# A change to a kernel

A Trainium2 kernel in raw Bass. Each change is traced through the code before it is run; then its result is given, and at the end why.

## The inputs

From the reference program:

~~~python
kernel_name = 'mk_seq_preln_d1_jaxref_r4_edf942'
_drawn_inputs = setup_inputs
def setup_inputs(seed: int=0):
    np.random.seed(seed)
    _w = jnp.asarray
    def _L0_attn_setup():
        import jax, jax.numpy as jnp
        import numpy as np
        import math
        B, S, D = (8, 512, 256)
        def _trunc_normal(key, shape, fan_in, fan_out):
            std = math.sqrt(2.0 / (fan_in + fan_out))
            return jax.random.truncated_normal(key, -3.0, 3.0, shape, jnp.float32) * std
        key = jax.random.key(seed)
        kx, kq, kk, kv, ko = jax.random.split(key, 5)
        return {'in_features': jax.random.normal(kx, (B, S, D), jnp.float32), 'Wq': _trunc_normal(kq, (D, D), D, D), 'Wk': _trunc_normal(kk, (D, D), D, D), 'Wv': _trunc_normal(kv, (D, D), D, D), 'Wo': _trunc_normal(ko, (D, D), D, D)}
    _L0_attn_in = _L0_attn_setup()
    def _L0_ffn_setup():
        import jax, jax.numpy as jnp
        import numpy as np
        E = 8
        D = 256
        H = 512
        TOP_K = 2
        key = jax.random.key(seed)
        k_x, k_g, k_w1, k_w2 = jax.random.split(key, 4)
        B, S = (4, 512)
        inp = {'input': jax.random.normal(k_x, (B, S, D), dtype=jnp.float32), 'Wg': jax.random.normal(k_g, (D, E), dtype=jnp.float32) * 0.02, 'W1': jax.random.normal(k_w1, (E, D, H), dtype=jnp.float32) * 0.02, 'b1': jnp.zeros((E, H), dtype=jnp.float32), 'W2': jax.random.normal(k_w2, (E, H, D), dtype=jnp.float32) * 0.02, 'b2': jnp.zeros((E, D), dtype=jnp.float32)}
        return inp
    _L0_ffn_in = _L0_ffn_setup()
    _d = {'L0_attn_in_features': _L0_attn_in['in_features'], 'L0_attn_Wq': _L0_attn_in['Wq'], 'L0_attn_Wk': _L0_attn_in['Wk'], 'L0_attn_Wv': _L0_attn_in['Wv'], 'L0_attn_Wo': _L0_attn_in['Wo'], 'L0_ffn_Wg': _L0_ffn_in['Wg'], 'L0_ffn_W1': _L0_ffn_in['W1'], 'L0_ffn_b1': _L0_ffn_in['b1'], 'L0_ffn_W2': _L0_ffn_in['W2'], 'L0_ffn_b2': _L0_ffn_in['b2']}
    _x0 = _d['L0_attn_in_features']
    _d['L0_attn_in_features'] = jax.random.normal(jax.random.fold_in(jax.random.key(seed), 1), (1, 4096, 256), dtype=_x0.dtype)
    del _x0
    return _d
def setup_inputs(seed=0):
    import zlib
    import numpy as np
    out = dict(_drawn_inputs(seed))
    spreads = {'L0_ffn_b1': (0.0, 0.365), 'L0_ffn_b2': (0.0, 0.1)}
    factors = {}
    for name, (base, spread) in spreads.items():
        noise = np.random.default_rng([zlib.crc32(name.encode()), seed]).standard_normal(out[name].shape)
        drawn = base * np.exp(spread * noise) if base else spread * noise
        out[name] = jnp.asarray(drawn.astype(out[name].dtype))
    for name, factor in factors.items():
        out[name] = (out[name] * factor).astype(out[name].dtype)
    return out
~~~

## The kernel

This version passes the check below. Parts that the changes do not touch are left out, as marked.

~~~python
from contextlib import ExitStack
import numpy as np
import concourse.bass as bass
from concourse import mybir
F32, F32R, I32, U32 = (mybir.dt.float32, mybir.dt.float32r, mybir.dt.int32, mybir.dt.uint32)
ALU, ACT, AX = mybir.AluOpType, mybir.ActivationFunctionType, mybir.AxisListType
BF16 = mybir.dt.bfloat16
P = 128
S, D, E, H = 4096, 256, 8, 512
DC, HC = D // P, H // P
NT = S // P
NP2 = NT // 2
SCALE = 1.0 / float(np.sqrt(D))
EPS = 1e-5
LOW = -3.0e38
REGION = S + P
ZERO_TILE = E * REGION
ROW = D + 4
C_TOK, C_E1, C_GD, C_G2 = D, D + 1, D + 2, D + 3
E_BITS = E.bit_length() - 1
FU = 8
FT = 2 * S // P + E - 1
TAB = 12
NA = 40
RA = NA // FU
assert NA <= 4 * (TAB + 1) - (E - 1) and NA % FU == 0
FR = FT // FU
REST = FT - FR * FU
FTP = (FR + 1) * FU
SPARE = FTP - 2 * S // P
OUT_ROWS = S + (1 + SPARE) * P
VW, VL, WW = D + E + 2, D + E, D + 2 * E
ORDER = (0, 1, 2) + tuple(range(NP2 - 1, 2, -1))
BIG = ORDER.index(NP2 - 1)
SEQ = (0, 1, 2, NP2 - 1) + tuple(range(3, NP2 - 1))
AT = {p: j for j, p in enumerate(SEQ)}
LEAD, SUB_AHEAD, EXP_AHEAD, LOW_AHEAD = 5, 3, 2, 1
SLOTS = 21
RING = SLOTS * 4 * P
UNITS = [(b, i) for b in ORDER for i in range(b + 1)]
PLACE = [k for k, b in enumerate(ORDER) for _ in range(b + 1)]
NU = len(UNITS)
def first(k):
    return PLACE.index(k)
def last(k):
    return first(k) + ORDER[k]
def pair_of(u):
    b, i = UNITS[u]
    return b if i == 0 else i - 1
def steps_of_units():
    products = []
    for u in range(NU):
        k = PLACE[u]
        if k <= BIG:
            products.append(max(last(k) + LEAD, products[-1] + 1 if products else 0))
        else:
            products.append(products[-1] + 1)
    scores = list(range(NU))
    for u in reversed(range(last(BIG) + 1, NU)):
        k = PLACE[u]
        scores[u] = products[first(k)] - LEAD - 1 - (last(k) - u)
        if u + 1 < NU:
            scores[u] = min(scores[u], scores[u + 1] - 1)
    assert all(a < b for a, b in zip(scores, scores[1:]))
    return scores, products
SC_STEP, PV_STEP = steps_of_units()
STEPS = PV_STEP[-1] + 1
# ... lines 68 to 76 stand in the diff
L_STEP = [s + 1 for s in OUT_STEP]
# ... lines 78 to 84 stand in the diff
        slot.append(k)
        held.append(holder[k])
        holder[k], free[k] = u, PV_STEP[u]
    return slot, held, holder
SLOT, HELD, LAST_IN = ring_slots()
def products_until(byte0, byte1):
    size = 4 * 4 * P
    return max(LAST_IN[k] + 1 for k in range(byte0 // size, min((byte1 - 1) // size, SLOTS - 1) + 1))
W_LAST = [max(u for u in range(NU) if pair_of(u) // 2 == e) for e in range(E)]
W_ORDER = sorted(range(E), key=lambda e: W_LAST[e])
W1_STEP = [max(SC_STEP[W_LAST[e]], V_STEP[-1]) + 1 for e in W_ORDER]
W2_LOAD = [PV_STEP[W_LAST[e]] + 1 for e in W_ORDER]
W1_WAIT, W2_WAIT = 3, 4
W2_STEP = [s + W2_WAIT for s in W2_LOAD]
EARLY_W2 = E - 2
assert W1_STEP[-1] + W1_WAIT < END and W2_STEP[EARLY_W2 - 1] + 1 < END and R_STEP[-1] < END
LOAD_STEP = SC_STEP[-1] + 2
ROWS_STEP = STEPS - 4
CHOOSE_TURN, MASK_TURN, STATS_TURN, SCALE_TURN, RANK_TURN, NORM_TURN, SLOTS_TURN, SCATTER_TURN = 3, 2, 4, 4, 6, 7, 8, 9
TAB_TURN, TAB_PS_TURN, TAB_COPY_TURN = 9, 14, 15
def moe_block(nc, x, wq, wk, wv, wo, wg, w1, b1, w2, b2, out):
    xg = nc.dram_tensor("xg_rows", (ZERO_TILE + SPARE * P, ROW), F32, kind="Internal").ap()
    x_tiles = x[0].rearrange("(n p) d -> p n d", p=P)
    out_tiles = out.rearrange("(n p) d -> p n d", p=P)
    es = ExitStack()
    with es:
        def sb(name, shape, dt=F32, stack=es):
            return stack.enter_context(nc.sbuf_tensor(name, shape, dt))
        def sem(name):
            return es.enter_context(nc.semaphore(name))
        ident = sb("ident", [P, P])
        ones_e = sb("ones_e", [P, E])
        upper = sb("upper", [P, P], BF16)
        ones_h = sb("ones_h", [P, P], BF16)
        base_row = sb("base_row", [P, 2, E], BF16)
        causal = sb("causal", [P, P])
        half_neg = sb("half_neg", [P, 2])
        one_zero = sb("one_zero", [P, 2])
        iota_e = sb("iota_e", [P, E])
        tok_ids = sb("tok_ids", [P, NT], I32)
        wg_sb = sb("wg_sb", [P, DC, E])
        wg_c = sb("wg_c", [P, DC, E])
        wog = sb("wog", [P, DC, E])
        x_logit = sb("x_logit", [P, NT, E])
        logit = sb("logit", [P, 2, 2, E])
        pad_row = sb("pad_row", [P, ROW])
        tile_e = sb("tile_e", [P, FTP])
        tab_i = sb("tab_i", [P, 2, FTP], I32)
        tab_words = sb("tab_words", [P, FR + 1], I32)
        word_of = sb("word_of", [P, FR + 1], BF16)
        cnt = sb("cnt", [P, 4, E])
        full = sb("full", [P, 2, E])
        done = sb("done", [P, E + 1])
        past = sb("past", [P, 2, E])
        tab_c = sb("tab_c", [P, 4])
        tab_cb = sb("tab_cb", [P, 1], BF16)
        cnt_i = sb("cnt_i", [P, E], I32)
# ... lines 142 to 146 left out
        mv = sb("mv", [P, NP2, 2, 2])
        x_var = sb("x_var", [P, NP2, 2])
        x_rstd = sb("x_rstd", [P, NP2, 2])
        x_std = sb("x_std", [P, NP2, 2])
        x_bias = sb("x_bias", [P, NP2, 2])
# ... lines 152 to 183 left out
            ring_all = sb("ring", [P, RING + 4 * (WW - D)], F32, under)
        ring_lo_all = A("ring_lo", [P, RING + 4 * (WW - D)], F32R)
        ring, ring_lo = (r[:, 0:RING].rearrange("p (k n) -> p k n", n=4 * P) for r in (ring_all, ring_lo_all))
        p_hi = A("p_hi", [P, 2, 4 * P], F32R)
        max_all = A("max_all", [P, 2 * P])
        wb_0 = (SLOTS - 2) * 4 * P
# ... lines 190 to 219 left out
        ps = es.enter_context(nc.psum_tensor("ps", [P, 8, 512], F32))
        ps_s, ps_m, ps_o = ps[:, 0:2, :], ps[:, 2, :], ps[:, 3:5, 0:VW]
        ps_x, ps_v, ps_r = ps[:, 5, :], ps[:, 6:8, 0:WW], ps[:, 7, :]
# ... lines 223 to 232 left out
        x_loaded = [sem(f"x_loaded{j}") for j in range(NP2)]
        x_stats1, x_stats, x_eps, x_scaled, x_normed = map(
            sem, ("x_stats1", "x_stats", "x_eps", "x_scaled", "x_normed"))
        xt_ps, xt_hi_done, xt_done = map(sem, ("xt_ps", "xt_hi_done", "xt_done"))
        v_ps, v_hi_done, v_done = map(sem, ("v_ps", "v_hi_done", "v_done"))
        q_ps, q_hi_done, q_done = map(sem, ("q_ps", "q_hi_done", "q_done"))
        scores_ps, scores_saved, masked, max_chain, block_max_done = map(
            sem, ("scores_ps", "scores_saved", "masked", "max_chain", "block_max_done"))
# ... lines 241 to 268 left out
        def at_step(steps, s):
            return [n for n, at_s in enumerate(steps) if at_s == s]
# ... lines 271 to 299 left out
        def _(sp):
# ... lines 301 to 313 left out
            def load_w1(e):
                sp.wait_ge(scores_ps, W_LAST[e] + 1)
                sp.wait_ge(v_ps, NP2)
# ... lines 317 to 331 left out
            for j in range(2, NP2):
# ... lines 333 to 335 left out
            for s in range(END):
                for k in at_step(OUT_STEP, s):
                    store_x1(k)
                for n in at_step(W1_STEP, s):
                    load_w1(W_ORDER[n])
                for n in at_step(W2_LOAD, s):
                    load_w2(W_ORDER[n])
                if s == LOAD_STEP:
                    sp.wait_ge(scores_ps, NU)
                    sp.wait_ge(max_t_ps, NP2)
# ... lines 346 to 357 left out
                for k in at_step(R_STEP, s):
                    if k + 2 < NP2:
# ... lines 360 to 363 left out
            store_x1(NP2 - 1)
            for k in range(2):
                sp.wait_ge(x1_stored[k], 16 * NP2 // 2)
# ... lines 367 to 394 left out
        def _(pe):
# ... lines 396 to 404 left out
            x_bank, r_bank = [None], [None]
            def take(bank, free_at):
                if bank[0] is not None:
                    pe.wait_ge(*bank[0])
                bank[0] = free_at
            def transpose_x(j, dst):
                pe.wait_ge(x_normed, j + 1)
                for c in range(DC):
                    for a in range(2):
                        ins = nc.tensor.transpose(dst[:, c * 2 * P + a * P:c * 2 * P + (a + 1) * P],
                                                  x_at(j)[:, a, c * P:(c + 1) * P], ident[:])
                ins.then_inc(xt_ps, 1)
            def values(j):
                p = SEQ[j]
                pe.wait_ge(xt_done, j + 1)
                if j > 0:
                    pe.wait_ge(v_done, j)
                take(r_bank, (v_done, j + 1))
# ... lines 423 to 428 left out
            def queries(k):
                j = AT[ORDER[k]]
                pe.wait_ge(xt_done, j + 1)
                take(x_bank, (q_done, k + 1))
                for m in range(DC):
                    col = slice(m * P, (m + 1) * P)
                    ins = three(ps_x[:, m * 2 * P:(m + 1) * 2 * P],
# ... lines 436 to 438 left out
            def scores(u):
# ... lines 440 to 442 left out
                if k <= BIG:
                    pe.wait_ge(xt_done, AT[pair_of(u)] + 1)
# ... lines 445 to 454 left out
            def transpose_rows(t, u, early):
                pe.wait_ge(xf_loaded[u], 16 * (t // FU + 1) if isinstance(t, int) else 16 * early)
                if isinstance(t, int) and t == 0:
                    pe.wait_ge(max_all_done, NP2)
# ... lines 459 to 476 left out
            def weigh_values(u):
                (b, i), k = UNITS[u], PLACE[u]
                if k <= BIG:
# ... lines 480 to 498 left out
            def rank(b):
                pe.wait_ge(hot_ready, b + 1)
                take(r_bank, (slots_ready, b + 1))
# ... lines 502 to 504 left out
                nc.tensor.matmul(ps_rank, ones_h[:], flat(cums), start=False, stop=True).then_inc(rank_ps, 1)
            def count_rows(b):
                pe.wait_ge(hot_ready, b + 1)
                take(r_bank, None)
                nc.tensor.matmul(ps_count, ones_h[:], base_row[:, 0], start=True, stop=False)
                nc.tensor.matmul(ps_count, ones_h[:], cums[:, 1], start=False, stop=False)
                nc.tensor.matmul(ps_count, ones_h[:], mask[:, 1], start=False, stop=True).then_inc(counts_ps, 1)
            def spread_tables(n):
                pe.wait_ge(tab_c_ready, n + 1)
                take(r_bank, (tab_ready, n + 1))
                for k in range(3):
                    nc.tensor.transpose(ps_tab[:, k], tab_c[:, k:k + 1].to_broadcast([P, P]), ident[:])
                nc.tensor.matmul(ps_word, tab_cb[:].to_broadcast([P, P]), word_of[:], start=True, stop=True
                                 ).then_inc(tab_ps, 1)
            pe.wait_ge(consts_ready, 1)
            pe.wait_ge(wqk_loaded, 32)
            for ic in range(DC):
                for oc in range(DC):
                    ins = nc.tensor.matmul(ps_a[:, ic * D:(ic + 1) * D], raw[:, 0, oc, ic * P:(ic + 1) * P],
                                           raw[:, 1, oc, :], start=(oc == 0), stop=(oc == DC - 1))
            ins.then_inc(wstage_ps, 1)
            pe.wait_ge(wg_loaded, 16)
            for c in range(DC):
                ins = nc.tensor.matmul(ps_mean[:, 0:E], mean_of, wg_sb[:, c], start=c == 0, stop=c == DC - 1)
            ins.then_inc(wg_mean_ps, 1)
            pe.wait_ge(wvo_loaded, 32)
            for oc in range(DC):
                for cc in range(DC):
                    ins = nc.tensor.transpose(ps_wot[:, oc * D + cc * P:oc * D + (cc + 1) * P],
                                              raw[:, 3, cc, oc * P:(oc + 1) * P], ident[:])
            ins.then_inc(wstage_ps, 1)
            pe.wait_ge(wg_c_ready, 1)
            for oc in range(DC):
                for cc in range(DC):
                    ins = nc.tensor.matmul(ps_wog[:, oc * E:(oc + 1) * E], raw[:, 3, cc, oc * P:(oc + 1) * P],
                                           wg_c[:, cc], start=(cc == 0), stop=(cc == DC - 1))
            ins.then_inc(wog_ps, 1)
            transpose_x(0, ps_x)
            transpose_x(1, ps_r)
            pe.wait_ge(wstage_sb, 2)
            for dc in range(DC):
                for oc in range(DC):
                    ins = nc.tensor.matmul(ps_b[:, dc * D:(dc + 1) * D], raw[:, 2, oc, dc * P:(dc + 1) * P],
                                           wot[:, oc, :], start=(oc == 0), stop=(oc == DC - 1))
            pe.wait_ge(wog_ready, 1)
            for dc in range(DC):
                for oc in range(DC):
                    ins = nc.tensor.matmul(ps_wbg[:, dc * E:(dc + 1) * E], raw[:, 2, oc, dc * P:(dc + 1) * P],
                                           wog[:, oc], start=(oc == 0), stop=(oc == DC - 1))
            ins.then_inc(wstage_ps, 1)
            x_bank[0], r_bank[0] = (xt_done, 1), (xt_done, 2)
            queries(0)
            pe.wait_ge(wstage_sb, 3)
            values(0)
            queries(1)
            for s in range(END):
                for p in at_step(V_STEP, s):
# ... lines 562 to 570 stand in the diff
                    rank(b)
                if s == COPY_STEP:
                    spread_tables(0)
                if s in SC_AT:
                    scores(SC_AT[s])
                for k in at_step(MAX_STEP, s):
# ... lines 577 to 582 stand in the diff
                    transpose_rows(0, 0, 1)
                if s == ROWS_STEP + 2:
                    transpose_rows(1, 1, 1)
            def up(t, u, e):
                pe.wait_ge(fx_done, t + 1)
                if not (isinstance(t, int) and t < 2):
                    pe.wait_ge(h_done, t - 1)
                w = lambda m, c: m[:, c, bass.ds(e, 1), :].rearrange("p a n -> p (a n)")
                three(ps[:, u % 2, :], [((fx_hi[:, u % 2, c], fx_lo[:, u % 2, c]), (w(w1_hi, c), w(w1_lo, c)))
                                        for c in range(DC)]).then_inc(h_ps, 1)
            def down(t, u, e):
                pe.wait_ge(ht_done, t + 1)
                if not (isinstance(t, int) and t < 2):
                    pe.wait_ge(y_biased, t - 1)
                w = lambda m, c: m[:, bass.ds(e, 1), c * D:(c + 1) * D].rearrange("p a n -> p (a n)")
                three(f_y[:, u % 2], [((ht_hi[:, u % 2, c], ht_lo[:, u % 2, c]), (w(w2_hi, c), w(w2_lo, c)))
                                              for c in range(HC)]).then_inc(y_ps, 1)
            def transpose_h(t, u):
                pe.wait_ge(h_done, t + 1)
                if not (isinstance(t, int) and t < 2):
                    pe.wait_ge(ht_done, t - 1)
                for c in range(HC):
                    ins = nc.tensor.transpose(f_h[:, u % 2, c * P:(c + 1) * P], h_sb[:, u % 2, c * P:(c + 1) * P], ident[:])
                ins.then_inc(ht_ps, 1)
            pe.wait_ge(scores_saved, NU)
            pe.wait_ge(w1_done, E)
            def turn(t, u, r):
                up(t, u, expert(words, u))
                if not (isinstance(t, int) and t in (0, FT - 1)):
                    transpose_rows(t + 1, (u + 1) % FU, r + 1 if u < FU - 1 else r + 2)
                if isinstance(t, int) and t == RANK_TURN:
                    count_rows(NP2 - 1)
                    rank(NP2 - 1)
                if isinstance(t, int) and t == TAB_PS_TURN:
                    spread_tables(1)
                if not (isinstance(t, int) and t < 2):
                    if isinstance(t, int) and t == 2:
                        pe.wait_ge(w2_done, E)
                        pe.wait_ge(logit_ready, NP2)
                    down(t - 2, (u - 2) % FU, expert(words, u - 2))
                transpose_h(t, u)
            regs = word_registers(pe)
            load_word(pe, regs, 0)
            pe.reg_mov(regs[0], regs[1])
            words = next_words(pe, regs)
            load_word(pe, regs, 1)
            for u in range(FU):
                turn(u, u, 0)
            words = next_words(pe, regs)
            for u in range(FU):
                turn(FU + u, u, 1)
                if u == FU // 2:
                    load_word(pe, regs, 2)
            with pe.Fori(2, RA - 1) as r:
                words = next_words(pe, regs)
                for u in range(FU):
                    turn(r * FU + u, u, r)
# ... lines 640 to 654 left out
        def _(act):
            copy = nc.scalar.copy
            def normalise(j):
                act.wait_ge(x_scaled, j + 1)
                for a in range(2):
                    ins = nc.scalar.activation(x_at(j)[:, a], x_at(j)[:, a], ACT.Identity, bias=x_bias[:, j, a:a + 1],
                                               scale=x_rstd[:, j, a:a + 1])
                ins.then_inc(x_normed, 1)
            def xt_high(j, src):
                act.wait_ge(xt_ps, j + 1)
                copy(xt_hi[:, :, toks(j)], to3(src, 2 * P)).then_inc(xt_hi_done, 1)
# ... lines 666 to 671 left out
            def q_high(k):
                act.wait_ge(q_ps, k + 1)
                copy(q_hi[:, k % 2], to3(ps_x, 2 * P)).then_inc(q_hi_done, 1)
            def save_scores(u):
                act.wait_ge(scores_ps, u + 1)
                if HELD[u] is not None:
# ... lines 678 to 689 left out
                if u >= 2:
                    act.wait_ge(pv_done, u - 1)
                copy(p_hi[:, u % 2, 0:width(u)], slot(u)).then_inc(p_hi_done, 1)
            def x2_normalise(k):
                act.wait_ge(x1_scaled, k + 1)
                for a in range(2):
                    if k >= 2:
                        act.wait_ge(scattered[2 * (k % 2) + a], 32 * (k // 2))
                    nc.scalar.activation(rows[:, 2 * (k % 2) + a, 0:D], x1[:, k % 2, a], ACT.Identity,
                                         bias=x1_bias[:, a:a + 1], scale=x1_rstd[:, a:a + 1]).then_inc(x2_ready, 1)
            def gate_exp(k):
                act.wait_ge(gap_ready, k + 1)
                act.wait_ge(x1_scaled, k + 1)
                if k > 0:
                    act.wait_ge(row_ready, k)
                for a in range(2):
                    ins = nc.scalar.activation(ex[:, a:a + 1], top_gap[:, a:a + 1], ACT.Exp, scale=x1_rstd[:, a:a + 1])
                ins.then_inc(ex_ready, 1)
            def w1_high(e):
                act.wait_ge(w1_loaded[e], 16)
                copy(w1_hi[:, :, e], w1_lo[:, :, e].bitcast(F32)).then_inc(w1_hi_done, 1)
            def fx_high(t, u):
                act.wait_ge(fx_ps, t + 1)
                if not (isinstance(t, int) and t < 2):
                    act.wait_ge(h_ps, t - 1)
                copy(fx_hi[:, u % 2].rearrange("p c n -> p (c n)"), f_x).then_inc(fx_hi_done, 1)
            def w2_high(e):
                act.wait_ge(w2_loaded[e], 16)
                copy(w2_hi[:, e, 0:HC * D], w2_lo[:, e, 0:HC * D].bitcast(F32)).then_inc(w2_hi_done, 1)
            act.dma_start(wg_sb[:], wg.rearrange("(c p) e -> p c e", p=P)).then_inc(wg_loaded, 16)
            for j in range(2):
                act.dma_start(x_at(j), x_tiles[:, 2 * SEQ[j]:2 * SEQ[j] + 2, :]).then_inc(x_loaded[j], 16)
            normalise(0)
            normalise(1)
            act.wait_ge(wstage_ps, 1)
            copy(wa_hi[:].rearrange("p c n -> p (c n)"), ps_a).then_inc(wstage_hi, 1)
            act.wait_ge(wstage_ps, 2)
            copy(wot.rearrange("p c n -> p (c n)"), ps_wot).then_inc(wstage_sb, 1)
            act.wait_ge(wog_ps, 1)
            copy(wog[:].rearrange("p c e -> p (c e)"), ps_wog).then_inc(wog_ready, 1)
            xt_high(0, ps_x)
            xt_high(1, ps_r)
            act.wait_ge(wstage_ps, 3)
            copy(wb_hi[:, :, D:VL], to3(ps_wbg, E))
            copy(wb_hi[:, :, VL:WW], wg_c[:])
            copy(wb_hi[:, :, 0:D], to3(ps_b, D)).then_inc(wstage_hi, 1)
            act.wait_ge(consts_ready, 1)
            normalise(2)
            normalise(3)
            q_high(0)
            v_high(0)
            q_high(1)
            act.wait_ge(dump_ready, 16)
            act.wait_ge(digit_ready, 4)
            copy(v_hi[:, :, VL:VW], one_zero[:, None, :].to_broadcast([P, NT, 2]))
            for s in range(END):
                for j in at_step(V_STEP, s):
# ... lines 747 to 754 stand in the diff
                if u is not None:
# ... lines 756 to 770 stand in the diff
                    w2_high(W_ORDER[n])
                if s == ROWS_STEP:
                    fx_high(0, 0)
                if s == ROWS_STEP + 2:
                    fx_high(1, 1)
            def ht_high(t, u):
                act.wait_ge(ht_ps, t + 1)
                if not (isinstance(t, int) and t < 2):
                    act.wait_ge(y_ps, t - 1)
                nc.scalar.activation(ht_hi[:, u % 2].rearrange("p c n -> p (c n)"), f_h[:, u % 2], ACT.Relu
                                     ).then_inc(ht_hi_done, 1)
            def y_gated(t, u):
                act.wait_ge(y_biased, t + 1)
                act.wait_ge(gate_ready, t + 1)
                if not (isinstance(t, int) and t < FU):
                    act.wait_ge(adds_in_order, t - FU + 2)
                nc.scalar.activation(y_sb[:, u], y_b[:, u % 2], ACT.Copy, scale=gate[:, u:u + 1]).then_inc(y_done, 1)
            def turn(t, u):
                if not (isinstance(t, int) and t in (0, FT - 1)):
                    fx_high(t + 1, (u + 1) % FU)
                if isinstance(t, int) and 0 < t < 3:
                    w2_high(W_ORDER[E - 3 + t])
                if isinstance(t, int) and t == NORM_TURN:
                    x2_normalise(NP2 - 1)
                    gate_exp(NP2 - 1)
                ht_high(t, u)
                if not (isinstance(t, int) and t < 2):
                    y_gated(t - 2, (u - 2) % FU)
            for u in range(FU):
                turn(u, u)
            for u in range(FU):
                turn(FU + u, u)
            with act.Fori(2, FR) as r:
                for u in range(FU):
                    turn(r * FU + u, u)
            for u in range(REST):
                turn(FR * FU + u, u)
            for t in (FT - 2, FT - 1):
                y_gated(t, t % FU)
        @block.vector
        def _(dve):
            V = nc.vector
            def low(dst, src, high):
                return V.tensor_tensor(dst, src, high.bitcast(F32), ALU.subtract)
            def x_statistics(j):
                dve.wait_ge(x_loaded[j], 16)
                if j > 0:
                    dve.wait_ge(x_stats, j)
                for a in range(2):
                    V.bn_stats(stat[:, a], x_at(j)[:, a]).then_inc(x_stats1, 1)
                dve.wait_ge(x_stats1, 2 * j + 2)
                apart(dve)
                for a in range(2):
                    ins = V.bn_aggr(mv[:, j, a], stat[:, a])
                ins.then_inc(x_stats, 1)
            def xt_low(j, src):
                dve.wait_ge(xt_hi_done, j + 1)
                low(xt_lo[:, :, toks(j)], to3(src, 2 * P), xt_hi[:, :, toks(j)]).then_inc(xt_done, 1)
# ... lines 829 to 832 left out
            def q_low(k):
                dve.wait_ge(q_hi_done, k + 1)
                low(q_lo[:, k % 2], to3(ps_x, 2 * P), q_hi[:, k % 2]).then_inc(q_done, 1)
# ... lines 836 to 986 left out
                link(V.tensor_reduce(tab_c[:, 3:4], past[:, 0], AX.X, ALU.add))
                V.tensor_scalar(tab_c[:, 0:1], tab_c[:, 3:4], E - 1.0, None, ALU.min)
                link(V.tensor_scalar(tab_cb[:], tab_c[:, 3:4], E - 1.0, None, ALU.min))
            def second_rows():
                link(V.tensor_tensor(past[:, 1], past[:, 0], cnt[:, 2], ALU.mult))
                link(V.tensor_reduce(tab_c[:, 3:4], past[:, 1], AX.X, ALU.add))
                link(V.scalar_tensor_tensor(tab_c[:, 2:3], done[:, 0:1], float(P), tab_c[:, 3:4], ALU.mult, ALU.add))
                link(V.tensor_tensor(tab_c[:, 1:2], tab_c[:, 2:3], iota_p[:, 1:2], ALU.add))
                link(V.tensor_tensor(past[:, 1], past[:, 0], cnt[:, 3], ALU.mult))
                link(V.tensor_reduce(tab_c[:, 3:4], past[:, 1, 0:E - 1], AX.X, ALU.add))
                V.tensor_scalar(tab_c[:, 2:3], tab_c[:, 3:4], float(NA), None, ALU.add).then_inc(tab_c_ready, 1)
            def w1_low(n):
                e = W_ORDER[n]
                dve.wait_ge(w1_hi_done, n + 1)
                low(w1_lo[:, :, e], w1_lo[:, :, e].bitcast(F32), w1_hi[:, :, e]).then_inc(w1_done, 1)
            def fx_low(t, u):
                dve.wait_ge(fx_hi_done, t + 1)
                low(fx_lo[:, u % 2].rearrange("p c n -> p (c n)"), f_x,
                    fx_hi[:, u % 2].rearrange("p c n -> p (c n)")).then_inc(fx_done, 1)
            def w2_low(n):
                e = W_ORDER[n]
                dve.wait_ge(w2_hi_done, n + 1)
                low(w2_lo[:, e, 0:HC * D], w2_lo[:, e, 0:HC * D].bitcast(F32), w2_hi[:, e, 0:HC * D]).then_inc(w2_done, 1)
            x_statistics(0)
            x_statistics(1)
            dve.wait_ge(wg_loaded, 16)
            dve.wait_ge(wg_mean_ps, 1)
            V.tensor_tensor(wg_c[:], wg_sb[:], ps_mean[:, None, 0:E].to_broadcast([P, DC, E]), ALU.subtract
                            ).then_inc(wg_c_ready, 1)
            x_statistics(2)
            x_statistics(3)
            dve.wait_ge(wstage_hi, 1)
            low(wa_lo[:].rearrange("p c n -> p (c n)"), ps_a, wa_hi[:].rearrange("p c n -> p (c n)")
                ).then_inc(wstage_sb, 1)
            xt_low(0, ps_x)
            xt_low(1, ps_r)
            dve.wait_ge(wstage_hi, 2)
            low(wb_lo[:, :, D:VL], to3(ps_wbg, E), wb_hi[:, :, D:VL])
            low(wb_lo[:, :, VL:WW], wg_c[:], wb_hi[:, :, VL:WW])
            low(wb_lo[:, :, 0:D], to3(ps_b, D), wb_hi[:, :, 0:D]).then_inc(wstage_sb, 1)
            q_low(0)
            v_low(0)
            q_low(1)
            dve.wait_ge(consts_ready, 1)
            dve.wait_ge(digit_ready, 1)
            V.tensor_tensor(digit, digit, ident[:, 0:FTP].rearrange("p (r u) -> p r u", u=FU), ALU.mult
                            ).then_inc(digit_ready, 1)
            dve.wait_ge(digit_ready, 2)
            apart(dve)
            V.tensor_reduce(word_f, digit, AX.X, ALU.add).then_inc(digit_ready, 1)
            dve.wait_ge(digit_ready, 3)
            apart(dve)
            V.tensor_copy(word_of[:], word_f).then_inc(digit_ready, 1)
            for s in range(END):
                for b in at_step(OUT_STEP, s):
                    attention_out(b)
                    x1_statistics(b)
                for p in at_step(V_STEP, s):
# ... lines 1045 to 1052 stand in the diff
                    slots(b)
                    if b == TAB:
                        first_table()
                if s == COPY_STEP:
                    copy_tables(0)
                for k in at_step(MAX_STEP, s):
                    max_of_queries(k)
                u = unit_ahead(s, LOW_AHEAD)
                if u is not None:
                    p_low(u)
                u = unit_ahead(s, SUB_AHEAD)
                if u is not None:
# ... lines 1065 to 1073 stand in the diff
                    w2_low(n)
                if s == ROWS_STEP:
                    fx_low(0, 0)
                if s == ROWS_STEP + 2:
                    fx_low(1, 1)
            def add_b1(t, u, e):
                dve.wait_ge(h_ps, t + 1)
                if not (isinstance(t, int) and t < 2):
                    dve.wait_ge(ht_ps, t - 1)
                V.tensor_tensor(h_sb[:, u % 2], ps[:, u % 2, :],
                                b1_sb[:, bass.ds(e, 1), :].rearrange("p a n -> p (a n)"), ALU.add).then_inc(h_done, 1)
            def ht_low(t, u):
                dve.wait_ge(ht_hi_done, t + 1)
                V.scalar_tensor_tensor(ht_lo[:, u % 2].rearrange("p c n -> p (c n)"), f_h[:, u % 2], 0.0,
                                       ht_hi[:, u % 2].rearrange("p c n -> p (c n)").bitcast(F32), ALU.max,
                                       ALU.subtract).then_inc(ht_done, 1)
            def add_b2(t, u, e):
                dve.wait_ge(y_ps, t + 1)
                if not (isinstance(t, int) and t < 2):
                    dve.wait_ge(y_done, t - 1)
                V.tensor_tensor(y_b[:, u % 2], f_y[:, u % 2],
                                b2_sb[:, bass.ds(e, 1), :].rearrange("p a n -> p (a n)"), ALU.add).then_inc(y_biased, 1)
            def gate_first(t, u, r):
                dve.wait_ge(xf_loaded[u], 16 * (r + 1))
                V.scalar_tensor_tensor(gsel[:, u:u + 1], xf[:, u, C_E1:C_E1 + 1], tile_e[:, bass.ds(t, 1)],
                                       xf[:, u, C_GD:C_GD + 1], ALU.is_equal, ALU.mult).then_inc(gate_chain, 1)
            def gate_second(t, u):
                dve.wait_ge(gate_chain, t + 1)
                if not (isinstance(t, int) and t < FU):
                    dve.wait_ge(y_done, t - FU + 1)
                V.tensor_tensor(gate[:, u:u + 1], gsel[:, u:u + 1], xf[:, u, C_G2:C_G2 + 1], ALU.add
                                ).then_inc(gate_ready, 1)
            attention_out(NP2 - 1)
            dve.wait_ge(fb_loaded, 32)
            def turn(t, u, r):
                gate_first(t, u, r)
                add_b1(t, u, expert(words, u))
                gate_second(t, u)
                if not (isinstance(t, int) and t in (0, FT - 1)):
                    fx_low(t + 1, (u + 1) % FU)
                if isinstance(t, int) and 0 < t < 3:
                    w2_low(E - 3 + t)
                if isinstance(t, int) and t == CHOOSE_TURN:
                    choose(NP2 - 1)
                if isinstance(t, int) and t == STATS_TURN:
                    x1_statistics(NP2 - 1)
                if isinstance(t, int) and t == SLOTS_TURN:
                    slots(NP2 - 1)
                if isinstance(t, int) and t == TAB_TURN:
                    second_tiles()
                if isinstance(t, int) and t == TAB_TURN + 1:
                    second_ends()
                if isinstance(t, int) and t == TAB_TURN + 2:
                    second_experts()
                if isinstance(t, int) and t == TAB_TURN + 3:
                    second_rows()
                if isinstance(t, int) and t == TAB_COPY_TURN:
# ... lines 1131 to 1165 left out
        def _(pool):
# ... lines 1167 to 1195 left out
            def x_scale(p):
                pool.wait_ge(x_stats, p + 1)
                apart(pool)
                G.tensor_scalar(x_var[:, p], mv[:, p, :, 1], EPS, None, ALU.add)
                G.tensor_scalar(x_bias[:, p], mv[:, p, :, 0], -1.0, None, ALU.mult).then_inc(x_eps, 1)
                pool.wait_ge(x_eps, 2 * p + 1)
                G.tensor_tensor(x_rstd[:, p], x_var[:, p], half_neg[:], ALU.pow).then_inc(x_eps, 1)
                pool.wait_ge(x_eps, 2 * p + 2)
                G.tensor_tensor(x_std[:, p], x_var[:, p], x_rstd[:, p], ALU.mult)
                G.tensor_tensor(x_bias[:, p], x_bias[:, p], x_rstd[:, p], ALU.mult).then_inc(x_scaled, 1)
            x_scale(0)
            x_scale(1)
            x_scale(2)
            x_scale(3)
# ... lines 1210 to 1214 left out
            link(G.iota(pad_row[:, C_TOK:C_TOK + 1].bitcast(I32), pattern=[[1, 1]], base=S, channel_multiplier=1))
            for k in range(2):
                link(G.tensor_scalar(base_row[0:1, k], iota_e[0:1, :], float(REGION), None, ALU.mult))
            for u in range(FU):
                ins = G.memset(digit[:, :, u:u + 1], float(E ** u))
            ins.then_inc(digit_ready, 1)
            link(G.memset(spare, 0.0))
            link(G.iota(spare[:, :, C_TOK:C_TOK + 1].bitcast(I32), pattern=[[P, SPARE], [0, 1]], base=S + P, channel_multiplier=1))
            pool.dma_start(xg[ZERO_TILE:ZERO_TILE + SPARE * P, :].rearrange("(n p) d -> p n d", p=P), spare
                           ).then_inc(dump_ready, 16)
            def x1_scale(b):
                pool.wait_ge(x1_stats, b + 1)
                if b > 0:
                    pool.wait_ge(x2_ready, 2 * b)
                apart(pool)
                G.tensor_scalar(x1_var[:], mv2[:, :, 1], EPS, None, ALU.add)
                G.tensor_scalar(x1_bias[:], mv2[:, :, 0], -1.0, None, ALU.mult).then_inc(x1_eps, 1)
                pool.wait_ge(x1_eps, 2 * b + 1)
                G.tensor_tensor(x1_rstd[:], x1_var[:], half_neg[:], ALU.pow).then_inc(x1_eps, 1)
                pool.wait_ge(x1_eps, 2 * b + 2)
                G.tensor_tensor(x1_bias[:], x1_bias[:], x1_rstd[:], ALU.mult).then_inc(x1_scaled, 1)
            def masks(b):
                pool.wait_ge(top_ready, b + 1)
                if b > 0:
                    pool.wait_ge(rank_ps, b)
                apart(pool)
                G.tensor_tensor(cums[:, 0], cums[:, 1], mask[:, 1], ALU.add).then_inc(hot_chain, 1)
                pool.wait_ge(hot_chain, 2 * b + 1)
                G.tensor_tensor(mask[:], hot[:, :, 0], hot[:, :, 1], ALU.add).then_inc(hot_chain, 1)
                pool.wait_ge(hot_chain, 2 * b + 2)
                apart(pool)
                G.tensor_tensor(cums[:, 1], cums[:, 0], mask[:, 0], ALU.add).then_inc(hot_ready, 1)
            def prepare_rows(b):
                pool.wait_ge(slots_ready, b + 1)
                pool.wait_ge(x2_ready, 2 * b + 2)
                apart(pool)
                pair = rows[:, 2 * (b % 2):2 * (b % 2) + 2]
                G.tensor_tensor(pair[:, :, C_G2:C_G2 + 1], ex[:, :, None], den[:, 1, :, None], ALU.mult
                                ).then_inc(row_chain, 1)
                G.tensor_copy(pair[:, :, C_E1:C_E1 + 1], top_f[:, :, 0:1])
                G.tensor_copy(slot_i[:, 2 * (b % 2):2 * (b % 2) + 2], slot_f[:])
                G.tensor_copy(pair[:, :, C_TOK:C_TOK + 1].bitcast(I32),
                              tok_ids[:, 2 * ORDER[b]:2 * ORDER[b] + 2, None])
                pool.wait_ge(row_chain, b + 1)
                apart(pool)
                G.tensor_scalar(pair[:, :, C_GD:C_GD + 1], pair[:, :, C_G2:C_G2 + 1], -2.0, 1.0, ALU.mult, ALU.add
                                ).then_inc(row_ready, 1)
            def scatter(b):
                pool.wait_ge(row_ready, b + 1)
                apart(pool)
                for k in range(2):
                    j = 2 * (b % 2) + k
                    for c in range(2):
                        G.indirect_dma_start(out=xg, out_offset=bass.IndirectOffsetOnAxis(ap=slot_i[:, j, c:c + 1].bitcast(U32), axis=0),
                                             in_=rows[:, j, :], in_offset=None).then_inc(scattered[j], 16)
            for s in range(END):
                for b in at_step(OUT_STEP, s):
# ... lines 1272 to 1280 stand in the diff
            pool.wait_ge(tab_ready, 1)
            def add_rows(t, u):
                before = pool.value_load(fence[0:1, bass.ds(t, 1)], min_val=0, max_val=FT)
                pool.wait_ge(y_done, t + 1)
                pool.wait_ge(adds_in_order, before + 1)
                apart(pool)
                G.indirect_dma_start(out=out, out_offset=bass.IndirectOffsetOnAxis(ap=xf[:, u, C_TOK:C_TOK + 1].bitcast(U32), axis=0),
                                     in_=y_sb[:, u], in_offset=None, compute_op=ALU.add).then_inc(added[u], 16)
            for t in range(2 * FU):
                if t == MASK_TURN:
                    masks(NP2 - 1)
                if t == SCALE_TURN:
                    x1_scale(NP2 - 1)
                if t == SCATTER_TURN:
                    prepare_rows(NP2 - 1)
                    scatter(NP2 - 1)
                add_rows(t, t % FU)
            with pool.Fori(2, RA) as r:
                for u in range(FU):
                    add_rows(r * FU + u, u)
            pool.wait_ge(tab_ready, 2)
            with pool.Fori(RA, FR) as r:
                for u in range(FU):
                    add_rows(r * FU + u, u)
            for u in range(REST):
                add_rows(FR * FU + u, u)
_INS = ["L0_attn_in_features", "L0_attn_Wq", "L0_attn_Wk", "L0_attn_Wv", "L0_attn_Wo", "L0_ffn_Wg", "L0_ffn_W1",
        "L0_ffn_b1", "L0_ffn_W2", "L0_ffn_b2"]
def kernel(**inputs):
    import numpy as _np
    import concourse.bacc as _bacc
    from concourse import mybir as _mybir
    from concourse.bass_utils import run_bass_kernel_spmd as _run
    nc = _bacc.Bacc("TRN2", target_bir_lowering=False, num_devices=1)
    arrays, args = {}, []
    for name in _INS:
        a = _np.ascontiguousarray(inputs[name])
        arrays[f"in_{name}"] = a
        args.append(nc.dram_tensor(f"in_{name}", a.shape, _mybir.dt.from_np(a.dtype), kind="ExternalInput").ap())
    args.append(nc.dram_tensor("out_0", (OUT_ROWS, D), _mybir.dt.float32, kind="ExternalOutput").ap())
    moe_block(nc, *args)
    r = _run(nc, [arrays], core_ids=[0])
    return r.results[0]["out_0"][:S].reshape(1, S, D)
~~~

## The check

Each version is built for the chip and then run in the instruction-level simulator with its race detector on. The run must end, and the outputs must be finite and agree with the reference within bounds. A version can fail by a data race, a semaphore race, a deadlock, NaN or inf, wrong values, a read of memory that it has not written, or a refusal by the build. The simulator fills memory that was never written with NaN and refuses most reads of bytes that still belong to an earlier tile.

## Change 1, to the kernel above

~~~diff
--- before.py
+++ after.py
@@ -68,9 +68,10 @@
 END = STEPS
 PV_AT = {s: u for u, s in enumerate(PV_STEP)}
 SC_AT = {s: u for u, s in enumerate(SC_STEP)}
-T_STEP = [None, None, 0, 2] + [p + 5 for p in range(3, NP2 - 1)]
-V_STEP = [None, 1, 3, 7, 10, 11, 12, 13, 14, 15, 16, 17, 18, 20, 22, 24]
-Q_STEP = [None, None, 2, 4, 21] + [SC_STEP[first(k - 1)] + 1 for k in range(BIG + 2, NP2)]
+T_STEP = [None, None, 0, 3] + [p + 5 for p in range(3, NP2 - 1)]
+V_STEP = [None, 1, 3, 6, 9, 11, 12, 14, 15, 16, 18, 19, 20, 21, 22, 24]
+X_STEP = [None] * 4 + [s - 5 for s in T_STEP[4:]]
+Q_STEP = [None, None, 2, 5, 21] + [SC_STEP[first(k - 1)] + 1 for k in range(BIG + 2, NP2)]
 MAX_STEP = [PV_STEP[first(k)] - 4 for k in range(NP2)]
 OUT_STEP = [PV_STEP[last(k)] + 1 for k in range(NP2 - 1)]
 X2_STEP = [s + 1 for s in OUT_STEP]
@@ -78,7 +79,8 @@
 R_STEP = [s + 3 for s in OUT_STEP]
 COPY_STEP = R_STEP[TAB] + 3
 def ring_slots():
-    free = [T_STEP[k] or 0 if k < NP2 else 0 if k < SLOTS - 2 else V_STEP[-1] for k in range(SLOTS)]
+    free = [(-1 if T_STEP[k] is None else T_STEP[k]) + 1 if k < NP2 else 0 if k < SLOTS - 2 else V_STEP[-1]
+            for k in range(SLOTS)]
     holder, slot, held = [None] * SLOTS, [], []
     for u in range(NU):
         k = max(k for k in range(SLOTS) if free[k] <= SC_STEP[u] and (holder[k] is None or free[k] < SC_STEP[u]))
@@ -562,9 +564,6 @@
                     values(p)
                 for p in at_step(Q_STEP, s):
                     queries(p)
-                for p in at_step(T_STEP, s):
-                    take(x_bank, (xt_done, p + 1))
-                    transpose_x(p, ps_x)
                 for b in at_step(R_STEP, s):
                     if b == TAB:
                         count_rows(b)
@@ -577,6 +576,9 @@
                     transpose_max(k)
                 for k in at_step(MAX_STEP, s - 1):
                     spread_max(k)
+                for j in at_step(T_STEP, s):
+                    take(x_bank, (xt_done, j + 1))
+                    transpose_x(j, ps_x)
                 if s in PV_AT:
                     weigh_values(PV_AT[s])
                 if s == ROWS_STEP:
@@ -747,8 +749,6 @@
                     v_high(j)
                 for k in at_step(Q_STEP, s):
                     q_high(k)
-                for j in at_step(T_STEP, s):
-                    xt_high(j, ps_x)
                 for k in at_step(MAX_STEP, s - 1):
                     save_max(k)
                 u = unit_ahead(s, LOW_AHEAD)
@@ -756,15 +756,16 @@
                     p_high(u)
                 if s in SC_AT:
                     save_scores(SC_AT[s])
+                for j in at_step(T_STEP, s):
+                    xt_high(j, ps_x)
                 u = unit_ahead(s, EXP_AHEAD)
                 if u is not None:
                     exps(u)
                 for b in at_step(X2_STEP, s):
                     x2_normalise(b)
                     gate_exp(b)
-                for j in at_step(T_STEP, s + 1):
-                    if j > 3:
-                        normalise(j)
+                for j in at_step(X_STEP, s - 3):
+                    normalise(j)
                 for n in at_step(W1_STEP, s - W1_WAIT):
                     w1_high(W_ORDER[n])
                 for n in at_step(W2_STEP[:EARLY_W2], s):
@@ -1045,8 +1046,6 @@
                     v_low(p)
                 for p in at_step(Q_STEP, s):
                     q_low(p)
-                for p in at_step(T_STEP, s):
-                    xt_low(p, ps_x)
                 for b in at_step(L_STEP, s):
                     choose(b)
                 for b in at_step(R_STEP, s):
@@ -1065,9 +1064,10 @@
                     shift(u)
                 if s in SC_AT:
                     running_max(SC_AT[s])
-                for j in at_step(T_STEP, s + 2):
-                    if j > 3:
-                        x_statistics(j)
+                for j in at_step(T_STEP, s):
+                    xt_low(j, ps_x)
+                for j in at_step(X_STEP, s):
+                    x_statistics(j)
                 for n in at_step(W1_STEP, s - W1_WAIT):
                     w1_low(n)
                 for n in at_step(W2_STEP[:EARLY_W2], s - 1):
@@ -1272,9 +1272,8 @@
                     x1_scale(b)
                 for b in at_step(L_STEP, s):
                     masks(b)
-                for j in at_step(T_STEP, s + 2):
-                    if j > 3:
-                        x_scale(j)
+                for j in at_step(X_STEP, s):
+                    x_scale(j)
                 for b in at_step(R_STEP, s):
                     prepare_rows(b)
                     scatter(b)
~~~

### Trace

1. The diff, hunk by hunk.
 - Tables: `T_STEP[3]` 2→3; `V_STEP` re-timed; new `X_STEP`, None for j<4 and then T-5; `Q_STEP[3]` 4→5.
 - `ring_slots`: an x tile's slot becomes free at T+1 instead of T, which changes `SLOT`, `HELD`, `LAST_IN`.
 - PE: `transpose_x(j, ps_x)` (bank 5, `x_bank`, `xt_ps`) moves from before `scores` to after `spread_max`.
 - ACT: `xt_high` moves behind `save_scores`; `normalise(j)` moves from T-1 to X+3 = T-2.
 - DVE: `xt_low` moves behind `running_max`; `x_statistics` moves from T-2 to X = T-5.
 - Pool: `x_scale` moves from T-2 to T-5.

2. Numbers. `ORDER` = 0,1,2,15,14,…,3 and `BIG` = 3. Units: u0 (block 0), u1-2, u3-5, u6-21 (block 15), u22-36 (block 14), and so on; NU = 136. `PV_STEP` = 5; 7,8; 10,11,12; 26..41; then u+20. `SC_STEP[u]` = u up to 36. `T_STEP` = None,None,0,3,8,9,…,19 (16 entries). `X_STEP[4..15]` = 3..14. `V_STEP` has 16 strictly increasing entries after None, ending at 24.

3. Do scores find their keys? u3 needs pair 2 (T=0, step 3). u6 needs pair 15, `AT`=3, `xt_done` ≥ 4, step 6, T=3. u10 needs pair 3, AT 4, step 10, T=8. u11: T=9. The last, u21, needs pair 14, AT 15, step 21, T=19. Each transpose is issued at least one step before its scores, so moving it behind `scores` in its own step starves nothing. Closed by `pe.wait_ge(xt_done, AT[pair_of(u)] + 1)`.

4. Do values find their tiles? V against T: j=2: 3/0; j=3: 6/3; j=4: 9/8; j=5: 11/9; j=6: 12/10; j=7: 14/11; j=15: 24/19. V is later everywhere. Consumers: u0 at step 5 uses pair 0; u1 at 7 uses pair 1 (V 1); u3 at 10 uses pair 2 (V 3); u6 at 26 uses pair 15 (V 6). All values are out by 24. No starvation.

5. Queries. `queries(2)` at step 2 needs `xt_done` 3 (T=0). `queries(3)` at step 5 needs `xt_done` 4 (T=3), and u6 reads it at step 6. Does `q_hi[:, 1]` get overwritten while k=1 needs it? Its units u1, u2 are issued at steps 1 and 2, before `queries(3)`; `q_high(3)` waits `q_ps` ≥ 4. The Trainium skill's TensorE page says MATMULs start and complete in program order, so that increment covers those reads. `queries(4)` stays at 21, after T=19.

6. Slot overwrite: may `save_scores` write a ring slot whose x tile has not been transposed? With the transpose after the scores of its step, free at T would be unsafe; the code uses T+1. By hand: free = 0,0,1,4,9,10,…,20 for k=0..15, 0 for 16-18, 24 for 19-20. u0→18, u1→17, u2→16, u3 (step 3)→2, u4 (step 4)→3, with T=3 one step before; u5→1, u6→18 (held by u0, PV 5<6), u7→0, u8→17 (7<8), u9→16 (8<9), u10→5 (T=9), u11→6 (T=10), …, u20→15 (T=19), u21→4, u22→3, u23→2, u24→20, u25→19, u26→1, u27→18. For u10 the transpose of tile 5 is issued at PE step 9, and `scores_ps` ≥ 11 follows it in program order. The reads of tile 5 by DVE and its rewrite by ACT come before `x_normed`, which the transpose waited on. Closed by `act.wait_ge(scores_ps, u + 1)`.

7. Does the `max(...)` of slots ever meet an empty set? A unit lives from u to u+20 inclusive in the longest phase, 21 slots with strict reuse. At u26, slot 1 is available; u27 takes u6's slot, u28 takes u7's, u29 takes u8's. For block 13, SC = u+1, so life shrinks. Never empty. Slots 19-20 hold wb: `values(15)` at step 24 is issued before `scores(24)` in that step.

8. `LAST_IN` moves: u10..u20 now use 5..15, where the earlier table gave 6..15 to u10..u19 and 5 to u20. Late blocks need fewer slots and `max` prefers high ones. Loads using `products_until` are in left-out lines; their waits are recomputed from the same table, so data safety follows. Whether such a wait could exceed `ROWS_STEP` = 152 cannot be settled from printed lines.

9. Bank 5 ordering. PE takes: queries(0), queries(1), transpose 2 (step 0), queries(2) (step 2), transpose 3 (step 3), queries(3) (step 5), transposes 4..15 (steps 8..19), queries(4) (21). Each take waits the previous holder's DVE increment, and `xt_low` itself waits `xt_hi_done`, so both readers have left. ACT and DVE serve the same order. At step 3 `transpose_max(1)` comes before `transpose_x(3)`; DVE runs `max_of_queries` before `xt_low`, and ACT runs `save_max` before `xt_high`, so this order holds even if the max path shares a bank.

10. Bank 7 ordering. `OUT_STEP` = 6,9,13, so R = 9,12,16, which now meet values at 9, 12 and 16. PE at 9: `values(4)` then `rank(0)`, whose take waits `v_done` ≥ 5. DVE at 9: `attention_out(1)` (products of step 8), `v_low(4)`, then `slots(0)`. No cycle. `values(5)` at 11 waits `slots_ready` 1, produced at 9. Steps 12 and 16 repeat this.

11. Cycle across engines from the later transposes? PE step 8: `scores(8)`, `transpose_x(4)`, `weigh_values(2)`. The transpose needs `x_normed` ≥ 5: `normalise(4)` is at ACT step 6, `x_scale(4)` at Pool step 3, `x_statistics(4)` at DVE step 3, load 4 issued before SP's step loop. ACT at 8 runs `p_high` (needs `pv_done` from step ≤7) and `save_scores(8)` (needs slot 17's u1, product at 7) before `xt_high(4)`. DVE at 8 does `p_low`, `shift`, `running_max(8)`, then `xt_low(4)`. PE waits for that only at step 9. The last trip, j=15: statistics 14, normalise 17, transpose 19.

12. Pool's early `x_scale`: at step 9 `x1_scale(1)` waits `x2_ready` ≥ 2, from ACT step 7, then `x_scale(10)` runs; ACT wants it at step 12. `prepare_rows` comes after it in the step. Counts of `x_eps` stay 2p+1, 2p+2 with p rising by one per step. No block is dropped: j=4..15 occur once in `X_STEP` on all three engines, and 2, 3 remain in the prologue.

13. `stat` is overwritten only after `dve.wait_ge(x_stats, j)`. x1 statistics interleave at 6, 9 and 13 as DVE work; their lines are left out. In-place `normalise` follows `x_scaled`, which follows `x_stats`, so the statistics reads are finished.

14. Weighing: no printed fault. The riskiest new access is `save_scores` writing over an x tile transposed one step earlier; the `+ 1` in `free` with `act.wait_ge(scores_ps, u + 1)` closes it. The residual risk is a left-out load wait against the changed `LAST_IN`. The forecast is a pass.

Verdict before the run: it passes the check (chance of passing: 87 in 100).

### Result

The version passed the check. It also gave the right result on a Trainium2 chip.

## Why change 1 passed

A near version failed with a data race:

~~~text
RaceCondition: Single-core race (core 0)
WRITE(ring) without proper synchronization with prior op READ(ring) which is PE instruction #161, but this WRITE is only synchronized with PE instructions through #158.
Prior Instruction I-1390 :  PE Matmult wait:S[x_normed]>=4 out=[dt.float32@ps_set+2560:[[4096, 128], [1, 128]]] in=[dt.float32@ident_set:[[128, 128], [1, 128]], dt.float32@ring_set+1536:[[10816, 128], [1, 128]]] start_tensor_calc=True stop_tensor_calc=True is_transpose=True tile_size=(128, 128) tile_position=(0, 0) 
[cut]
~~~

From that version to this one:

~~~diff
--- before.py
+++ after.py
@@ -80,5 +80,6 @@
 COPY_STEP = R_STEP[TAB] + 3
 def ring_slots():
-    free = [T_STEP[k] or 0 if k < NP2 else 0 if k < SLOTS - 2 else V_STEP[-1] for k in range(SLOTS)]
+    free = [(-1 if T_STEP[k] is None else T_STEP[k]) + 1 if k < NP2 else 0 if k < SLOTS - 2 else V_STEP[-1]
+            for k in range(SLOTS)]
     holder, slot, held = [None] * SLOTS, [], []
     for u in range(NU):
~~~

The weakest place is the reuse of an x tile's ring slot. `transpose_x` now stands behind `scores` in the same step, while `save_scores(u)` on ACT waits only for `act.wait_ge(scores_ps, u + 1)`. By the skill's TensorE page matmuls complete in program order, so that wait covers only PE work issued up to `scores(u)`. A transpose later in the same step is not covered.

The changed line `(-1 if T_STEP[k] is None else T_STEP[k]) + 1` frees the slot one step later. u3 (step 3) takes slot 2, and slot 3 first goes to u4 at step 4, after tile 3's transpose at step 3. u10 takes slot 5, whose transpose is at step 9.

The near version has `T_STEP[k] or 0`. There `free[3]` is 3, so u3 takes slot 3. The message fits: the read is a transpose waiting `x_normed` >= 4, from ring offset 1536 = 3 · 512, into `ps` offset 2560 = bank 5. The write is ordered only behind PE #158, likely the end of `scores(3)`, while the read is #161. In the original kernel the same free rule was safe because `transpose_x` preceded `scores` in the step. The deciding rule comes from the code and the skill page, and the message agrees.

The trace in hindsight. The forecast was right. Step 6 decided it: it stated that free at T would be unsafe with the new issue order, and its slot table recounts correctly. Step 2 is false in "`V_STEP` has 16 strictly increasing entries after None": there are 15 after None, 16 in all. Step 11 places `p_high` and `p_low` in step 8; `unit_ahead` is left out, and if it looks up `PV_AT` one step ahead, no product falls at step 9, so likely neither runs. Step 9 is wrong for block 1 in "ACT runs `save_max` before `xt_high`": ACT calls `save_max` under `at_step(MAX_STEP, s - 1)`, and `MAX_STEP[1]` is 3, so `save_max(1)` stands at step 4, after `xt_high(3)` at step 3. Step 8 left the load waits through `products_until` open, and step 13 the x1 statistics; the pass finds no fault in either for this version.

To carry over. When work that reads a buffer is moved behind the instruction whose semaphore releases that buffer's reuse, check that the static slot table frees the slot a step later, so that the awaited increment follows the read in the PE's program order.
